# A change to a kernel

A Trainium2 kernel in raw Bass. Each change is traced through the code before it is run; then its result is given, and at the end why.

## The inputs

From the reference program:

~~~python
kernel_name = 'mk_cond_resid_d4_seqx_r2_74f21f'
~~~

The reference program's inputs, by name, type and shape:

~~~text
x: float32 [2, 2048, 512]
cond_1024: float32 [2, 512]
L0_cond_base_layer: float32 [512, 512]
L0_cond_w1: float32 [512, 512]
L0_cond_b1: float32 [512]
L0_cond_w2: float32 [512, 8192]
L0_cond_b2: float32 [8192]
L0_cond_ln_g: float32 [512]
L0_cond_ln_b: float32 [512]
L1_cond_W_ih: float32 [512, 512]
L1_cond_W_hh: float32 [512, 512]
L1_cond_b_ih: float32 [512]
L1_cond_b_hh: float32 [512]
L2_cond_Wx: float32 [512, 2048]
L2_cond_Wh: float32 [512, 2048]
L2_cond_b: float32 [2048]
L3_cond_Wx: float32 [512, 2048]
L3_cond_Wh: float32 [512, 2048]
L3_cond_b: float32 [2048]
~~~

## The kernel

This version passes the check below. Parts that the changes do not touch are left out, as marked.

~~~python
from contextlib import ExitStack
import concourse.bass as bass
from concourse import mybir
F32 = mybir.dt.float32
BF16 = mybir.dt.bfloat16
ALU = mybir.AluOpType
ACT = mybir.ActivationFunctionType
AXX = mybir.AxisListType.X
P = 128
NB = 2
T = 2048
D = 512
NJ = 4
NH = 4
C = 32
RANK = 8
# ... lines 17 to 21 left out
HB = NH * NB
GB = NM * NB
DMA = 16
TILE = 256
NTILE = T // TILE
TCOL = NB * TILE
CH = 16
NCH = T // CH
TOK = NB * CH
QM = NM // 4
QN = QM * C
NS = 2
NMS = NM // NS
SPAN = PARTS * NS * NB
KEEP_WARM = 12
assert TOK == C and CH == 4 * NH
def block_cols(ap, h):
    return ap[:, P * h:P * h + P]
def upper(ap):
    names = " ".join("abcd"[:len(ap.shape) - 2])
    last = f"p {names} (n two) -> p {names} n two"
    return ap.bitcast(BF16).rearrange(last, two=2)[(slice(None),) * len(ap.shape) + (1,)]
def column_tile(nc, pe, out, stationary, moving, j, start, stop, load):
    return pe.add_instruction(mybir.InstMatmult(
        name=nc.get_next_instruction_name(), engine=mybir.EngineType.PE,
        ins=[pe.lower_ap(moving), pe.lower_ap(stationary)], outs=[pe.lower_ap(out)],
        start_tensor_calc=start, stop_tensor_calc=stop, tile_size=(P, C), tile_position=(0, C * j),
        ldweights=None if load else False, bass_skip_group_check=True))
class Memory:
    def __init__(self, nc, ctx):
        self.nc, self.ctx = nc, ctx
    def sb(self, name, shape, dt=F32):
        return self.ctx.enter_context(self.nc.sbuf_tensor(name, shape, dt))
    def ps(self, name):
        return self.ctx.enter_context(self.nc.psum_tensor(name, [P, 512], F32))
    def sem(self, name):
        return self.ctx.enter_context(self.nc.semaphore(name))
def load_blocked(eng, dst, src, sem):
    eng.dma_start(dst, src.rearrange("(h q) n -> q h n", q=P)).then_inc(sem, DMA)
def load_bias(eng, dst, src, sem):
    v = src.rearrange("(m q o) -> q m o", q=P, o=1)
    eng.dma_start(dst.rearrange("p (m o) -> p m o", o=1), v, allow_slow_non_contiguous=True).then_inc(sem, DMA)
GATE_RUNS = ((0, 0, 2), (2, 3, 1), (3, 2, 1))
NRUN = len(GATE_RUNS)
def load_gate_rows(eng, dst, src, sem):
    for to, of, n in GATE_RUNS:
        eng.dma_start(dst[:, D * to:D * (to + n)], src[:, D * of:D * (of + n)]).then_inc(sem, DMA)
def load_gate_blocked(eng, dst, src, sem):
    for to, of, n in GATE_RUNS:
        load_blocked(eng, dst[:, :, D * to:D * (to + n)], src[:, D * of:D * (of + n)], sem)
# ... lines 72 to 84 stand in the diff
        ln_g = m.sb("ln_g", [NB, D])
        ln_b = m.sb("ln_b", [NB, D])
# ... lines 87 to 95 stand in the diff
        whh = m.sb("whh", [P, NH, D])
        whh_t = m.sb("whh_t", [P, NH, D])
        bih_t = m.sb("bih_t", [P, NH])
# ... lines 99 to 125 stand in the diff
                count = [0]
                def done(step, label=None):
                    step.then_inc(s_dve, 1)
                    count[0] += 1
                    if label:
                        V[label] = count[0]
# ... lines 132 to 294 stand in the diff
        self.rows = place[0].rearrange("p (b r d) -> p b r d", b=NB, r=TILE // P)
        self.x_t = [place[1 + i].rearrange("p (h n) -> p h n", h=NH) for i in range(2)]
        self.s_rows, self.s_turn, self.s_copy = (m.sem(f"x_{n}") for n in ("rows", "turn", "copy"))
    def load_rows(self, eng, u):
        for b in range(NB):
            src = self.ins["x"][b, TILE * u:TILE * u + TILE, :].rearrange("(r p) d -> p r d", p=P)
            eng.dma_start(self.rows[:, b, :, :], src).then_inc(self.s_rows, DMA)
    def transpose(self, pe, u, bank, wait_bank=None):
        pe.wait_ge(self.s_rows, (u + 1) * NB * DMA)
        for h in range(NH):
            if wait_bank:
                wait_bank(h)
            for n in range(TCOL // P):
                mm = pe.transpose(bank[h][:, P * n:P * n + P],
                                  block_cols(self.rows[:, n * P // TILE, n % (TILE // P), :], h), self.ident[:, :])
            mm.then_inc(self.s_turn, 1)
    def copy(self, act, u, bank):
        for h in range(NH):
            act.wait_ge(self.s_turn, NH * u + h + 1)
            act.copy(self.x_t[u % 2][:, h, :], bank[h][:, :]).then_inc(self.s_copy, 1)
def front(nc, ins, keep, turn, x1_dram, pool_stream, cut_done, wx2):
    layer, wih_t, hterm = keep["layer"], keep["wih_t"], keep["hterm"]
# ... lines 317 to 329 stand in the diff
        with nc.Block() as block:
            @block.sync
            def _(sp):
                for u in range(2, NTILE):
                    sp.wait_ge(turn.s_turn, NH * u)
                    turn.load_rows(sp, u)
                sp.wait_ge(*cut_done)
                load_gate_blocked(sp, wx2[:, :, :], ins["Wx2"], s_wx)
                sp.wait_ge(s_store, NTILE * DMA)
                sp.wait_ge(s_wx, NRUN * DMA)
            block.gpsimd(pool_stream)
            @block.tensor
            def _(pe):
                for u in range(NTILE):
                    x_t = turn.x_t[u % 2]
                    pe.wait_ge(turn.s_copy, NH * u + NH)
                    for ho in range(NH):
                        to = banks(u, 0)[ho]
                        for b in range(NB):
                            for h in range(NH):
                                mm = pe.matmul(to[:, TILE * b:TILE * b + TILE], block_cols(layer[b][:, h, :], ho),
                                               x_t[:, h, TILE * b:TILE * b + TILE],
                                               start=(h == 0), stop=(h == NH - 1))
# ... lines 353 to 359 stand in the diff
                            pe.wait_ge(s_x0, NH * u + NH)
                        for h in range(NH):
                            mm = pe.matmul(to[:, :], block_cols(wih_t[:, h, :], ho), x0_t[:, h, :],
                                           start=(h == 0), stop=(h == NH - 1))
                        mm.then_inc(s_l1, 1)
            @block.scalar
            def _(act):
                for u in range(NTILE):
                    if u + 1 < NTILE:
                        turn.copy(act, u + 1, banks(u, 1))
                    for h in range(NH):
# ... lines 371 to 377 stand in the diff
                    act.dma_start(x1_dram[:, :, :, TILE * u:TILE * u + TILE], x1_t[:, :, :, :]).then_inc(s_store, DMA)
            @block.vector
            def _(dve):
                for u in range(NTILE):
                    x_t = turn.x_t[u % 2]
                    for h in range(NH):
# ... lines 384 to 398 stand in the diff
def cut_weights(m, source, parts, buffers, name, after=None):
    *raw, rest = buffers
    s_raw = [m.sem(f"{name}_raw{i}") for i in range(2)]
    s_cut = m.sem(f"{name}_cut")
    STEPS = 1 + PARTS * NS
    def by_tile(ap, s):
        return ap.rearrange("p (m s j c) -> p s j m c", m=NMS, s=NS, j=NJ)[:, s]
    def stream(pool):
        def load(h):
            load_gate_rows(pool, raw[h % 2], source[P * h:P * h + P, :], s_raw[h % 2])
        if after:
            pool.wait_ge(*after)
        load(0)
        for h in range(NH):
            w = raw[h % 2]
            if h:
                pool.wait_ge(s_cut, STEPS * h)
            if h + 1 < NH:
                load(h + 1)
            pool.wait_ge(s_raw[h % 2], (h // 2 + 1) * (NRUN * DMA))
# ... lines 419 to 433 left out
class Chunk:
    def __init__(self, v, i):
# ... lines 436 to 440 left out
        self.rows = c is None or 2 <= c <= NCH
# ... lines 442 to 446 left out
    def half(self, d=0):
# ... lines 448 to 451 left out
    def place(self, l, s):
        return divmod(s - LAG * l, CH)
# ... lines 454 to 459 left out
    def sums(self, s):
# ... lines 461 to 464 left out
        return [(l, d, *divmod(n, NH)) for l, d, n in found if self.number is None or 0 <= self.number + d < NCH]
# ... lines 466 to 468 left out
        before = Chunk(self.v, self.i - 1)
        return [(l, d - 1, q) for l, d, q, h in before.sums(CH - 1) if h == NH - 1]
def recurrence(nc, ins, keep, x1_dram, out):
    cond_t = keep["cond_t"]
    PAIR = (L2, L3)
    with ExitStack() as ctx:
        m = Memory(nc, ctx)
        wh = [keep["wh2"], keep["wh3"]]
        wx = [keep["wx2"], keep["wx3"]]
        bias = keep["bias_all"]
# ... lines 479 to 482 left out
        y_rows = m.sb("y_rows", [P, 2, NH * C])
        turned = [m.sb(f"turned{l}", [P, 2, QM, TOK]) for l in PAIR]
        xp = [keep["xp"][:, 2 * CH * GB * l:2 * CH * GB * (l + 1)].rearrange("p (i t n) -> p i t n", i=2, n=GB)
              for l in PAIR]
        gates_t = [m.sb(f"gates_t{l}", [P, NMS, NS * NB + C]) for l in PAIR]
        pre = [m.sb(f"pre{l}", [P, GB]) for l in PAIR]
        sig = [m.sb(f"sig{l}", [P, 3 * HB]) for l in PAIR]
        gc = [m.sb(f"gc{l}", [P, 2 * HB]) for l in PAIR]
        prod = [m.sb(f"prod{l}", [P, 2 * HB]) for l in PAIR]
        tanh_c = [m.sb(f"tanh_c{l}", [P, HB]) for l in PAIR]
        state = [m.sb(f"state{l}", [P, NH, SPAN + NB * (NS - 1)]) for l in PAIR]
        gates = [m.ps(f"gates{l}") for l in PAIR]
        proj = [[m.ps(f"proj{l}_{i}") for i in range(2)] for l in PAIR]
        unused = m.ps("runused")
        names = ("mm", "xp", "trans", "pre", "pre_o", "g", "prod", "c", "tanh", "h", "r1", "r2", "res",
                 "proj", "turn", "ready")
        S = [{n: m.sem(f"r{l}_{n}") for n in names} for l in PAIR]
# ... lines 500 to 504 left out
        s_out = [m.sem(f"r_out{i}") for i in range(2)]
        OUT = NJ * NB * DMA
        def part(st, k):
            first = NS * NB * k + NB * (NS - 1)
            return st[:, :, first:first + NB]
        def placed(st, h, s):
            first = NB * (NS - 1 - s)
            return upper(st[:, h:h + 1, first:first + SPAN]).rearrange("p o n -> p (o n)")
        def load_x1(eng, dst, slot, chunk, sem):
            eng.dma_start(dst[:, slot], x1_dram[:, :, :, bass.ds(chunk * CH, CH)]).then_inc(sem[slot], DMA)
# ... lines 515 to 522 left out
        with nc.Block() as block:
# ... lines 524 to 530 left out
            def _(dve):
                for l in PAIR:
# ... lines 533 to 538 left out
                    dve.tensor_copy(part(st, 0), cond_t[:, :, :]).then_inc(s_init, 1)
# ... lines 540 to 543 left out
        with nc.Block() as block:
            @block.sync
            def _(sp):
                def store(d, t):
                    sp.wait_ge(s_yr, t.at(d + 1))
                    i = t.slot(d)
                    for j in range(NJ):
                        for b in range(NB):
                            first = C * j + CH * b
                            to = out[b, bass.ds(t.at(d) * CH, CH), :].rearrange("t (h j c) -> j t h c", j=NJ, c=C)[j]
                            sp.dma_start(to, y_rows[first:first + CH, i, :].rearrange("t (h c) -> t h c", c=C)
                                         ).then_inc(s_out[i], DMA)
# ... lines 556 to 564 left out
                for i in range(2):
                    sp.sem_inc(s_out[i], OUT)
                chunks(sp, emit)
                store(-2, Chunk(0, NCH + 1))
                for i in range(2):
                    sp.wait_ge(s_out[i], (NCH // 2 + 1) * OUT)
            @block.tensor
            def _(pe):
                def matmuls(l):
                    w = wh[l][:, :, :, :, :, :, :].rearrange("p h k j s m c -> p h k j s (m c)")
                    for h in range(NH):
                        for s in range(NS):
                            for k in range(PARTS):
                                for j in range(NJ):
                                    mm = column_tile(nc, pe, gates[l][C * j:C * j + SPAN, 0:NMS * C],
# ... lines 580 to 584 left out
                def project(l, t, d, q, h):
                    if h == 0:
                        if q == 0 and l == L2:
                            pe.wait_ge(s_x1p[t.slot(d)], (t.half(d) + 1) * DMA)
                        if q == 0 and l == L3:
                            pe.wait_ge(S[L2]["res"], t.at(d + 1) * CH + 1)
                        if t.reused(d, q):
                            pe.wait_ge(S[l]["turn"], t.quarters(d, q) - 2)
# ... lines 593 to 595 left out
                    for j in range(NJ):
                        mm = pe.matmul(proj[l][q % 2][C * j:C * j + C, 0:QN], tokens, w[:, j, QM * q:QM * q + QM, :],
                                       start=(h == 0), stop=(h == NH - 1),
                                       tile_position=(0, C * j), skip_group_check=True)
                    if h == NH - 1:
                        mm.then_inc(S[l]["proj"], 1)
                def keep_warm():
                    for k in range(KEEP_WARM):
                        for j in range(NJ):
                            pe.matmul(unused[C * j:C * j + 24, 0:P], wh[L2][:, 0, 0, j, 0, 0, 0:24],
                                      wh[L2][:, 0, 0, j, 0, 0:P // C, :].rearrange("p m c -> p (m c)"),
                                      start=True, stop=True, tile_position=(0, C * j), skip_group_check=True)
                def emit(t):
                    for s in range(t.steps):
                        layers, sums = t.layers(s), t.sums(s)
                        if t.number == 1 and s == 0:
                            pe.wait_ge(s_wx3, NRUN * DMA)
                        for l in layers:
                            pe.wait_ge(S[l]["r2"], t.count(l, s))
                            matmuls(l).then_inc(S[l]["mm"], 1)
# ... lines 616 to 619 left out
                for n in range(CH + AHEAD):
                    project(L2, Chunk(0, 0), n // CH, *divmod(n % CH, NH))
                chunks(pe, emit)
            @block.scalar
            def _(act):
                def emit(t):
                    for s in range(t.steps):
                        for l in t.layers(s):
# ... lines 628 to 630 left out
                            act.copy(gates_t[l][:, :, 0:NS * NB], xp[l][:, t.slot(d), i, :].rearrange(
# ... lines 632 to 634 left out
                            act.activation(sig[l][:, 0:2 * HB], pre[l][:, 0:2 * HB], ACT.Sigmoid)
                            act.activation(gc[l][:, 0:HB], pre[l][:, 2 * HB:3 * HB], ACT.Tanh).then_inc(S[l]["g"], 1)
                            act.wait_ge(S[l]["pre_o"], n)
                            act.activation(sig[l][:, 2 * HB:], pre[l][:, 3 * HB:], ACT.Sigmoid)
                            act.wait_ge(S[l]["c"], n)
                            act.activation(tanh_c[l][:, :], gc[l][:, HB:], ACT.Tanh).then_inc(S[l]["tanh"], 1)
                chunks(act, emit)
            @block.gpsimd
            def _(pool):
                def residual(l, t, s):
                    d, i = t.place(l, s)
                    dst = x2[:, t.slot(d, X2)] if l == L2 else y[:, t.slot(d)]
                    src = x1r[:, t.slot(d)] if l == L2 else x2[:, t.slot(d, X2)]
                    pool.wait_ge(S[l]["r2"], t.count(l, s) + 1)
                    pool.tensor_tensor(dst[:, :, :, i:i + 1], src[:, :, :, i:i + 1],
                                       part(state[l], 0).rearrange("p h (b o) -> p h b o", o=1),
                                       ALU.add).then_inc(S[l]["res"], 1)
                def add_bias(l, t, d, q):
                    pool.wait_ge(S[l]["turn"], t.quarters(d, q))
                    to = xp[l][:, t.slot(d), :, NB * QM * q:NB * QM * q + NB * QM]
                    pool.tensor_tensor(to.rearrange("p t (m b) -> p m b t", b=NB),
                                       turned[l][:, q % 2, :, :].rearrange("p m (b t) -> p m b t", b=NB),
                                       bias[l][:, QM * q:QM * q + QM, :].rearrange("p m (b t) -> p m b t", b=NB),
                                       ALU.add).then_inc(S[l]["ready"], 1)
                def emit(t):
                    for s in range(t.steps):
                        layers = t.layers(s)
                        for l in layers:
                            if l == L2 and s == 0:
                                pool.wait_ge(s_x1r[t.slot()], (t.half() + 1) * DMA)
# ... lines 665 to 674 left out
            def _(dve):
                def turn(l, t, d, q):
# ... lines 677 to 680 left out
                    dve.transpose(turned[l][:, q % 2, :, :],
                                  proj[l][q % 2][:, 0:QN].rearrange("p (m c) -> p m c", c=C)).then_inc(S[l]["turn"], 1)
                def turn_rows(t, d):
                    i = t.slot(d)
                    dve.wait_ge(S[L3]["res"], t.at(d + 1) * CH + 1)
                    dve.wait_ge(s_out[i], (t.half(d) + 1) * OUT)
                    dve.transpose(y_rows[:, i, :], y[:, i, :, :, :].rearrange("p h b t -> p (h b t)")).then_inc(s_yr, 1)
                def between(l, t, s):
                    if l == t.layers(s)[0]:
                        for x in t.done_before(s):
                            turn(x[0], t, *x[1:])
                        if t.rows and s == LAG - CH + 1:
                            turn_rows(t, -2)
                def emit(t):
                    for step in range(t.steps):
                        for l in t.layers(step):
                            s = S[l]
                            st = state[l]
                            n = t.count(l, step)
# ... lines 700 to 704 left out
                            dve.wait_ge(s["mm"], n)
                            dve.transpose(gates_t[l][:, :, NS * NB:],
                                          gates[l][:, 0:NMS * C].rearrange("p (m c) -> p m c", c=C)
                                          ).then_inc(s["trans"], 1)
                            dve.wait_ge(s["trans"], n)
                            dve.tensor_reduce(sums[:, 0:ifg], terms[:, 0:ifg], AXX, ALU.add).then_inc(s["pre"], 1)
                            dve.tensor_reduce(sums[:, ifg:], terms[:, ifg:], AXX, ALU.add).then_inc(s["pre_o"], 1)
                            between(l, t, step)
                            dve.wait_ge(s["res"], n)
                            dve.wait_ge(s["g"], n)
                            dve.tensor_tensor(prod[l][:, :], sig[l][:, 0:2 * HB], gc[l][:, :],
                                              ALU.mult).then_inc(s["prod"], 1)
                            dve.wait_ge(s["prod"], n)
                            dve.tensor_tensor(gc[l][:, HB:], prod[l][:, 0:HB], prod[l][:, HB:],
                                              ALU.add).then_inc(s["c"], 1)
                            dve.wait_ge(s["tanh"], n)
                            dve.tensor_tensor(part(st, 0), sig[l][:, 2 * HB:].rearrange("p (h b) -> p h b", h=NH),
                                              tanh_c[l][:, :].rearrange("p (h b) -> p h b", h=NH),
                                              ALU.mult).then_inc(s["h"], 1)
                            dve.wait_ge(s["h"], n)
                            dve.tensor_tensor(part(st, 1), part(st, 0), upper(part(st, 0)),
                                              ALU.subtract).then_inc(s["r1"], 1)
                            dve.wait_ge(s["r1"], n)
                            dve.tensor_tensor(part(st, 2), part(st, 1), upper(part(st, 1)),
                                              ALU.subtract).then_inc(s["r2"], 1)
                dve.sem_inc(S[L2]["r2"], 1)
                dve.sem_inc(S[L3]["r2"], 1)
                for q in range(4):
                    turn(L2, Chunk(0, 0), 0, q)
                chunks(dve, emit)
# ... lines 735 to 741 stand in the diff
            "ident": m.sb("ident", [P, P]),
            "cond_t": m.sb("cond_t", [P, NH, NB]),
            "hterm": m.sb("hterm", [P, NH, NB]),
            "bias": [m.sb("bias2", [P, NM]), m.sb("bias3", [P, NM])],
            "bias_all": [m.sb(f"bias_all{l}", [P, NM, TOK]) for l in range(2)],
        }
        area = [m.sb(f"area{i}", [P, NH * D])[:, :] for i in range(3)]
        keep["layer"] = [area[b].rearrange("p (h d) -> p h d", h=NH) for b in range(NB)]
# ... lines 750 to 758 stand in the diff
        buffers = [keep["wx2"][:, i, :] for i in range(3)]
        cut2, cut2_done = cut_weights(m, ins["Wh2"], keep["wh2"], buffers, "wh2")
        cut3, cut3_done = cut_weights(m, ins["Wh3"], keep["wh3"], buffers, "wh3", after=cut2_done)
        s_bias = m.sem("f_bias")
        def pool_stream(pool):
            for l in range(2):
                pool.memset(keep["bias_all"][l][:, :, :], 0.0).then_inc(s_bias, 1)
            pool.wait_ge(s_bias, 2)
            for l in range(2):
                for mblk in range(NM):
                    cols = keep["bias_all"][l][:, mblk, :]
                    pool.tensor_scalar(cols, cols, keep["bias"][l][:, mblk:mblk + 1], None, ALU.add).then_inc(s_bias, 1)
            cut2(pool)
            cut3(pool)
        front(nc, ins, keep, turn, x1_dram, pool_stream, cut3_done, keep["wx2"])
        recurrence(nc, ins, keep, x1_dram, out)
NAMES = {
    "x": "x", "cond": "cond_1024", "base": "L0_cond_base_layer", "w1": "L0_cond_w1", "b1": "L0_cond_b1",
    "w2": "L0_cond_w2", "b2": "L0_cond_b2", "ln_g": "L0_cond_ln_g", "ln_b": "L0_cond_ln_b",
    "W_ih": "L1_cond_W_ih", "W_hh": "L1_cond_W_hh", "b_ih": "L1_cond_b_ih", "b_hh": "L1_cond_b_hh",
    "Wx2": "L2_cond_Wx", "Wh2": "L2_cond_Wh", "b_l2": "L2_cond_b",
    "Wx3": "L3_cond_Wx", "Wh3": "L3_cond_Wh", "b_l3": "L3_cond_b",
}
def kernel(**inputs):
# ... lines 783 to 786 left out
    arrays, ins = {}, {}
    for short, name in NAMES.items():
        a = np.ascontiguousarray(inputs[name])
        arrays[f"in_{short}"] = a
        ins[short] = nc.dram_tensor(f"in_{short}", a.shape, mybir.dt.from_np(a.dtype), kind="ExternalInput").ap()
    out = nc.dram_tensor("out", (NB, T, D), F32, kind="ExternalOutput").ap()
    build(nc, ins, out)
    result = run_bass_kernel_spmd(nc, [arrays], core_ids=[0])
    return result.results[0]["out"]
~~~

## The check

Each version is built for the chip and then run in the instruction-level simulator with its race detector on. The run must end, and the outputs must be finite and agree with the reference within bounds. A version can fail by a data race, a semaphore race, a deadlock, NaN or inf, wrong values, a read of memory that it has not written, or a refusal by the build. The simulator fills memory that was never written with NaN and refuses most reads of bytes that still belong to an earlier tile.

## Change 1, to the kernel above

~~~diff
--- before.py
+++ after.py
@@ -72,13 +72,15 @@
 def load_gate_bias(eng, dst, src, sem):
     for to, of, n in GATE_RUNS:
         load_bias(eng, dst[:, NH * to:NH * (to + n)], src[D * of:D * (of + n)], sem)
-def condition(nc, ins, keep, turn, xw_dram):
+def condition(nc, ins, keep, turn):
     ident, cond_t, layer, wih_t, hterm = keep["ident"], keep["cond_t"], keep["layer"], keep["wih_t"], keep["hterm"]
     W2N = 1024
     NPIECE = 2 * D * RANK // W2N
     NW2 = 4
-    WC = W2N // NJ
-    ND = WC // RANK
+    NI = RANK // NJ
+    ND = W2N // RANK
+    HALF = NPIECE // 2
+    ORDER = [*range(HALF, NPIECE), *range(HALF)]
     with ExitStack() as ctx:
         m = Memory(nc, ctx)
         cond = m.sb("cond", [NB, D])
@@ -87,9 +89,14 @@
         centred = m.sb("centred", [NB, D])
         square = m.sb("square", [NB, D])
         stat = m.sb("stat", [NB, 8])
+        ahead = m.sb("ahead", [NB, 3])
         ae = m.sb("ae", [NB, D])
-        ae_t = m.sb("ae_t", [P, NH, NB])
-        hid_t = m.sb("hid_t", [P, NH, C])
+        cond_p = m.sb("cond_p", [P, NH, C])
+        ae_p = m.sb("ae_p", [P, NH, C])
+        hid_p = m.sb("hid_p", [P, NI, NH, C])
+        select = m.sb("select", [P, NPIECE, NI, C])
+        mask = m.sb("mask", [P, NB])
+        rows = [m.sb(f"rows{i}", [P, P]) for i in range(2)]
         w1 = m.sb("w1", [P, NH, D])
         b1_t = m.sb("b1_t", [P, NH])
         wih = m.sb("wih", [P, NH, D])
@@ -99,27 +106,36 @@
         bhh_t = m.sb("bhh_t", [P, NH])
         base = m.sb("base", [P, NH, D])
         w2 = [m.sb(f"w2_{i}", [P, NH, W2N]) for i in range(NW2)]
-        b2 = m.sb("b2", [P, NPIECE, WC])
-        xw = m.sb("xw", [P, NPIECE, RANK, ND])
-        xab = m.sb("xab", [RANK, NB, 2 * D])
-        bank = [m.ps(f"cbank{i}") for i in range(6)]
+        b2 = m.sb("b2", [P, W2N])
+        xa = m.sb("xa", [P, NB, D])
+        xb = m.sb("xb", [P, D])
+        bank = [m.ps(f"cbank{i}") for i in range(4)]
+        factor = [m.ps(f"cfactor{i}") for i in range(2)]
+        by_row = m.ps("cby_row")
         small = m.ps("csmall")
+        s_cond = m.sem("c_cond")
         s_ln = m.sem("c_ln")
         s_w1 = m.sem("c_w1")
-        s_wt = m.sem("c_wt")
+        s_whh, s_wih = m.sem("c_whh"), m.sem("c_wih")
         s_bias = m.sem("c_bias")
         s_base = m.sem("c_base")
         s_w2 = [m.sem(f"c_w2_{i}") for i in range(NW2)]
         s_b2 = m.sem("c_b2")
-        s_out = m.sem("c_out")
-        s_back = m.sem("c_back")
-        s_pool = m.sem("c_pool")
+        s_zero, s_ident, s_select = m.sem("c_zero"), m.sem("c_ident"), m.sem("c_select")
         s_dve = m.sem("c_dve")
-        s_act = m.sem("c_act")
-        s_pe = m.sem("c_pe")
-        J_COND, J_AE, J_HID, J_TR, J_TERM, J_XW = 1, 2, 3, 4, 12, 13
-        J_LAYER = J_XW + NPIECE
+        s_sqrt, s_gelu = m.sem("c_sqrt"), m.sem("c_gelu")
+        s_whh_t, s_wih_t = m.sem("c_whh_t"), m.sem("c_wih_t")
+        s_cond_t, s_ae_t, s_hid_r, s_hid_t = (m.sem(f"c_{n}") for n in ("cond_t", "ae_t", "hid_r", "hid_t"))
+        s_turn, s_term_r, s_term_t = m.sem("c_turn"), m.sem("c_term_r"), m.sem("c_term_t")
+        s_xw, s_layer, s_factor = m.sem("c_xw"), m.sem("c_layer"), m.sem("c_factor")
+        s_made = m.sem("c_made")
+        ZERO = 6
+        NBIAS = 2 + 2 * NRUN
         V = {}
+        def by_rank(ap, i, j):
+            return ap.rearrange("p (d r) -> p r d", r=RANK)[:, NJ * i + j, :]
+        def of_piece(n):
+            return slice(ND * (n % HALF), ND * (n % HALF) + ND)
         with nc.Block() as block:
             @block.vector
             def _(dve):
@@ -132,163 +148,193 @@
                 def chained(step, label=None):
                     done(step, label)
                     dve.wait_ge(s_dve, count[0])
-                dve.wait_ge(s_ln, 5 * DMA)
+                dve.wait_ge(s_cond, DMA)
                 chained(dve.tensor_reduce(stat[:, 0:1], cond[:, :], AXX, ALU.add))
                 chained(dve.tensor_scalar(stat[:, 1:2], stat[:, 0:1], 1.0 / D, None, ALU.mult))
                 chained(dve.tensor_scalar(centred[:, :], cond[:, :], stat[:, 1:2], None, ALU.subtract))
                 chained(dve.tensor_tensor(square[:, :], centred[:, :], centred[:, :], ALU.mult))
                 chained(dve.tensor_reduce(stat[:, 7:8], square[:, :], AXX, ALU.add))
                 chained(dve.tensor_scalar(stat[:, 2:3], stat[:, 7:8], 1.0 / D, EPS, ALU.mult, ALU.add), "variance")
-                dve.wait_ge(s_act, 1)
+                dve.wait_ge(s_sqrt, 1)
                 chained(dve.reciprocal(stat[:, 4:5], stat[:, 3:4]))
                 chained(dve.tensor_tensor(stat[:, 5:6], stat[:, 4:5], stat[:, 4:5], ALU.mult))
                 chained(dve.tensor_tensor(stat[:, 6:7], stat[:, 5:6], stat[:, 2:3], ALU.mult))
                 chained(dve.tensor_scalar(stat[:, 5:6], stat[:, 6:7], -0.5, 1.5, ALU.mult, ALU.add))
                 chained(dve.tensor_tensor(stat[:, 6:7], stat[:, 5:6], stat[:, 4:5], ALU.mult))
                 chained(dve.tensor_scalar(centred[:, :], centred[:, :], stat[:, 6:7], None, ALU.mult))
+                dve.wait_ge(s_ln, 2 * NB * DMA)
                 chained(dve.tensor_tensor(square[:, :], centred[:, :], ln_g[:, :], ALU.mult))
-                chained(dve.tensor_tensor(ae[:, :], square[:, :], ln_b[:, :], ALU.add))
-                dve.wait_ge(s_pe, J_COND)
-                done(dve.tensor_copy(cond_t[:, :, :], small[:, 0:HB].rearrange("p (h b) -> p h b", h=NH)), "cond_t")
-                dve.wait_ge(s_pe, J_AE)
-                done(dve.tensor_copy(ae_t[:, :, :], small[:, 16:16 + HB].rearrange("p (h b) -> p h b", h=NH)), "ae_t")
-                for k in range(8):
-                    to = (whh_t if k < 4 else wih_t)[:, k % 4, :]
-                    dve.wait_ge(s_pe, J_TR + k)
-                    done(dve.tensor_copy(to, bank[k % 4][:, :]), f"turned{k}")
-                dve.wait_ge(s_pe, J_TERM)
-                dve.wait_ge(s_bias, (2 + 2 * NRUN) * DMA)
+                chained(dve.tensor_tensor(ae[:, :], square[:, :], ln_b[:, :], ALU.add), "ae")
+                dve.wait_ge(s_zero, ZERO)
+                dve.wait_ge(s_ae_t, 1)
+                done(dve.tensor_copy(ae_p[:, :, 0:NB], small[:, 16:16 + HB].rearrange("p (h b) -> p h b", h=NH)), "ae_p")
+                dve.wait_ge(s_cond_t, 1)
+                for to in (cond_t[:, :, :], cond_p[:, :, 0:NB]):
+                    done(dve.tensor_copy(to, small[:, 0:HB].rearrange("p (h b) -> p h b", h=NH)), "cond_t")
+                dve.wait_ge(s_hid_r, 1)
+                done(dve.tensor_copy(rows[0][:, :], by_row[:, 0:P]), "hid_r")
+                dve.wait_ge(s_ident, 2)
+                done(dve.tensor_reduce(mask[:, :], ident[:, :].rearrange("p (k b) -> p b k", b=NB), AXX, ALU.add), "mask")
+                dve.wait_ge(s_gelu, NH)
+                done(dve.tensor_copy(hid_p[:, 1, :, NB:2 * NB], hid_p[:, 0, :, 0:NB]), "hid_p")
+                def second(k):
+                    dve.wait_ge(s_xw, k + 1)
+                    done(dve.tensor_copy(xb[:, of_piece(ORDER[k])], factor[1][:, of_piece(ORDER[k])]), f"xb{k}")
+                second(0)
+                second(1)
+                dve.wait_ge(s_term_r, 1)
+                done(dve.tensor_copy(rows[1][:, :], by_row[:, P:2 * P]), "term_r")
+                second(2)
+                dve.wait_ge(s_term_t, 1)
+                dve.wait_ge(s_bias, NBIAS * DMA)
                 for h in range(NH):
-                    done(dve.tensor_scalar(hterm[:, h, :], small[:, 64 + NB * h:64 + NB * h + NB],
+                    done(dve.tensor_scalar(hterm[:, h, :], small[:, 2 * P + C * h:2 * P + C * h + NB],
                                            bhh_t[:, h:h + 1], bih_t[:, h:h + 1], ALU.add, ALU.add))
-                dve.wait_ge(s_b2, NJ * NB * DMA)
-                for n in range(NPIECE):
-                    dve.wait_ge(s_pe, J_XW + n)
-                    done(dve.tensor_tensor(xw[:, n, :, :], bank[4 + n % 2][:, 0:WC].rearrange("p (d r) -> p r d", r=RANK),
-                                           b2[:, n, :].rearrange("p (d r) -> p r d", r=RANK), ALU.add), f"xw{n}")
-                dve.wait_ge(s_base, DMA)
-                for k in range(NB * NH):
-                    b, h = divmod(k, NH)
-                    dve.wait_ge(s_pe, J_LAYER + k)
-                    done(dve.tensor_tensor(layer[b][:, h, :], bank[k % 4][:, :], base[:, h, :], ALU.add), f"layer{k}")
+                second(3)
+                dve.wait_ge(s_dve, V["mask"])
+                for k in range(HALF, NPIECE):
+                    n = ORDER[k]
+                    dve.wait_ge(s_xw, k + 1)
+                    for b in range(NB):
+                        step = dve.tensor_scalar(xa[:, b, of_piece(n)], factor[0][:, of_piece(n)], mask[:, b:b + 1],
+                                                 None, ALU.mult)
+                        step.then_inc(s_factor, 1)
+                    if k == HALF:
+                        dve.wait_ge(s_base, DMA)
+                    for b in range(NB):
+                        dve.wait_ge(s_layer, NB * n + b + 1)
+                        dve.tensor_tensor(layer[b][:, n, :], bank[(NB * n + b) % 4][:, :], base[:, n, :],
+                                          ALU.add).then_inc(s_made, 1)
             @block.sync
             def _(sp):
-                sp.dma_start(cond[:, :], ins["cond"]).then_inc(s_ln, DMA)
+                sp.dma_start(cond[:, :], ins["cond"]).then_inc(s_cond, DMA)
+                load_blocked(sp, w1[:, :, :], ins["w1"], s_w1)
                 for dst, src in ((ln_g, ins["ln_g"]), (ln_b, ins["ln_b"])):
                     for b in range(NB):
                         sp.dma_start(dst[b:b + 1, :], src.rearrange("(o d) -> o d", o=1)).then_inc(s_ln, DMA)
-                load_blocked(sp, w1[:, :, :], ins["w1"], s_w1)
                 load_bias(sp, b1_t[:, :], ins["b1"], s_w1)
-                sp.dma_start(whh[:, :, :], ins["W_hh"].rearrange("(a p) i -> p a i", p=P)).then_inc(s_wt, DMA)
-                sp.dma_start(wih[:, :, :], ins["W_ih"].rearrange("(a p) i -> p a i", p=P)).then_inc(s_wt, DMA)
-                load_bias(sp, bih_t[:, :], ins["b_ih"], s_bias)
-                load_bias(sp, bhh_t[:, :], ins["b_hh"], s_bias)
-                load_gate_bias(sp, keep["bias"][0][:, :], ins["b_l2"], s_bias)
-                load_gate_bias(sp, keep["bias"][1][:, :], ins["b_l3"], s_bias)
-                sp.wait_ge(s_pool, 3)
-                for j in range(NJ):
-                    for b in range(NB):
-                        src = ins["b2"].rearrange("(o n j i) -> j o n i", o=1, n=NPIECE, j=NJ)[j]
-                        sp.dma_start(b2[C * j + b:C * j + b + 1, :, :], src).then_inc(s_b2, DMA)
-                load_blocked(sp, base[:, :, :], ins["base"], s_base)
-                turn.load_rows(sp, 0)
+                sp.wait_ge(s_zero, ZERO)
+                sp.dma_start(b2[0:NPIECE, :], ins["b2"].rearrange("(n i) -> n i", i=W2N)).then_inc(s_b2, DMA)
+                for k, n in enumerate(ORDER):
+                    if k >= NW2:
+                        sp.wait_ge(s_xw, k - NW2 + 1)
+                    load_blocked(sp, w2[k % NW2][:, :, :], ins["w2"][:, W2N * n:W2N * n + W2N], s_w2[k % NW2])
                 sp.wait_ge(turn.s_turn, NH)
                 turn.load_rows(sp, 1)
-                for half in range(2):
-                    first, end = NPIECE // 2 * half, NPIECE // 2 * (half + 1)
-                    sp.wait_ge(s_dve, V[f"xw{end - 1}"])
-                    for b in range(NB):
-                        for j in range(NJ):
-                            to = xw_dram[b:b + 1, :, :].rearrange("o r (n j d) -> j o n r d", n=NPIECE, j=NJ)[j]
-                            sp.dma_start(to[:, first:end], xw[C * j + b:C * j + b + 1, first:end, :, :]).then_inc(s_out, DMA)
-                    sp.wait_ge(s_out, NB * NJ * (half + 1) * DMA)
-                    cols = slice(D * half, D * half + D)
-                    sp.dma_start(xab[:, :, cols], xw_dram.rearrange("b r n -> r b n")[:, :, cols]).then_inc(s_back, DMA)
-                sp.wait_ge(s_bias, (2 + 2 * NRUN) * DMA)
-                sp.wait_ge(s_back, 2 * DMA)
             @block.gpsimd
             def _(pool):
-                pool.memset(ident[:, :], 0.0).then_inc(s_pool, 1)
-                pool.memset(hid_t[:, :, :], 0.0).then_inc(s_pool, 1)
-                pool.memset(b2[:, :, :], 0.0).then_inc(s_pool, 1)
-                pool.wait_ge(s_pool, 3)
+                pool.memset(ident[:, :], 0.0).then_inc(s_ident, 1)
+                pool.memset(ahead[:, :], 1.0).then_inc(s_zero, 1)
+                pool.wait_ge(s_ident, 1)
                 pool.affine_select(out=ident[:, :], in_=ident[:, :], compare_op=ALU.not_equal, fill=1.0,
-                                   base=0, pattern=[[-1, P]], channel_multiplier=1).then_inc(s_pool, 1)
+                                   base=0, pattern=[[-1, P]], channel_multiplier=1).then_inc(s_ident, 1)
+                for zero in (cond_p[:, :, :], ae_p[:, :, :], hid_p[:, :, :, :], select[:, :, :, :], b2[:, :]):
+                    pool.memset(zero, 0.0).then_inc(s_zero, 1)
+                pool.wait_ge(s_w1, 2 * DMA)
+                pool.dma_start(whh[:, :, :], ins["W_hh"].rearrange("(a p) i -> p a i", p=P)).then_inc(s_whh, DMA)
+                pool.dma_start(wih[:, :, :], ins["W_ih"].rearrange("(a p) i -> p a i", p=P)).then_inc(s_wih, DMA)
+                pool.wait_ge(s_zero, ZERO)
+                pool.wait_ge(s_ident, 2)
+                for i in range(NI):
+                    for b in range(NB):
+                        pool.tensor_copy(select[:, :, i, NB * i + b], ident[:, 0:NPIECE]).then_inc(s_select, 1)
+                load_bias(pool, bih_t[:, :], ins["b_ih"], s_bias)
+                load_bias(pool, bhh_t[:, :], ins["b_hh"], s_bias)
+                load_gate_bias(pool, keep["bias"][0][:, :], ins["b_l2"], s_bias)
+                load_gate_bias(pool, keep["bias"][1][:, :], ins["b_l3"], s_bias)
+                load_blocked(pool, base[:, :, :], ins["base"], s_base)
+                turn.load_rows(pool, 0)
             @block.scalar
             def _(act):
-                for n in range(NPIECE):
-                    if n == 1:
-                        act.wait_ge(s_w1, 2 * DMA)
-                    if n == NW2:
-                        act.wait_ge(s_dve, V["variance"])
-                        act.activation(stat[:, 3:4], stat[:, 2:3], ACT.Sqrt).then_inc(s_act, 1)
-                        act.wait_ge(s_pool, 4)
-                        act.wait_ge(s_w1, 2 * DMA)
-                        act.wait_ge(s_pe, J_HID)
-                        for h in range(NH):
-                            act.activation(hid_t[:, h, 0:NB], small[:, 32 + NB * h:32 + NB * h + NB], ACT.Gelu,
-                                           bias=b1_t[:, h:h + 1]).then_inc(s_act, 1)
-                    if n >= NW2:
-                        act.wait_ge(s_pe, J_XW + n - NW2)
-                    load_blocked(act, w2[n % NW2][:, :, :], ins["w2"][:, W2N * n:W2N * n + W2N], s_w2[n % NW2])
+                act.wait_ge(s_zero, 1)
+                act.activation(ahead[:, 1:2], ahead[:, 0:1], ACT.Sqrt)
+                act.wait_ge(s_dve, V["variance"])
+                act.activation(stat[:, 3:4], stat[:, 2:3], ACT.Sqrt).then_inc(s_sqrt, 1)
+                act.activation(ahead[:, 2:3], ahead[:, 0:1], ACT.Gelu)
+                act.wait_ge(s_zero, ZERO)
+                act.wait_ge(s_w1, 2 * DMA)
+                act.wait_ge(s_hid_t, 1)
+                for h in range(NH):
+                    act.activation(hid_p[:, 0, h, 0:NB], small[:, P + C * h:P + C * h + NB], ACT.Gelu,
+                                   bias=b1_t[:, h:h + 1]).then_inc(s_gelu, 1)
+                for k in range(4):
+                    act.wait_ge(s_turn, k + 1)
+                    act.copy(whh_t[:, k, :], bank[k][:, :]).then_inc(s_whh_t, 1)
+                for k in range(4):
+                    act.wait_ge(s_turn, 4 + k + 1)
+                    act.copy(wih_t[:, k, :], bank[k][:, :]).then_inc(s_wih_t, 1)
                 turn.copy(act, 0, bank)
             @block.tensor
             def _(pe):
-                pe.wait_ge(s_pool, 4)
-                pe.wait_ge(s_ln, 5 * DMA)
+                def turned(rows, k):
+                    for a in range(4):
+                        mm = pe.transpose(bank[k][:, P * a:P * a + P], block_cols(rows[:, a, :], k), ident[:, :])
+                    mm.then_inc(s_turn, 1)
+                def rows_by_tile(out, columns, moving):
+                    for h in range(NH):
+                        for j in range(NJ):
+                            mm = pe.matmul(out[C * j:C * j + C, :], columns[:, h, :], block_cols(moving[:, h, :], j),
+                                           start=(h == 0), stop=(h == NH - 1),
+                                           tile_position=(0, C * j), skip_group_check=True)
+                    return mm
+                def product(k):
+                    n = ORDER[k]
+                    pe.wait_ge(s_w2[k % NW2], (k // NW2 + 1) * DMA)
+                    to = factor[1 - k // HALF][:, of_piece(n)]
+                    for i in range(NI):
+                        for h in range(1 + NH):
+                            for j in range(NJ):
+                                columns = hid_p[:, i, h - 1, :] if h else select[:, n, i, :]
+                                moving = by_rank(w2[k % NW2][:, h - 1, :] if h else b2[:, :], i, j)
+                                mm = pe.matmul(to[C * j:C * j + C, :], columns, moving,
+                                               start=(i == 0 and h == 0), stop=(i == NI - 1 and h == NH),
+                                               tile_position=(0, C * j), skip_group_check=True)
+                    mm.then_inc(s_xw, 1)
+                pe.wait_ge(s_ident, 2)
+                pe.wait_ge(s_cond, DMA)
                 for h in range(NH):
                     mm = pe.transpose(small[:, NB * h:NB * h + NB], block_cols(cond[:, :], h), ident[0:NB, 0:NB])
-                mm.then_inc(s_pe, 1)
-                pe.wait_ge(s_dve, V["cond_t"])
+                mm.then_inc(s_cond_t, 1)
+                pe.wait_ge(s_dve, V["ae"])
                 for h in range(NH):
                     mm = pe.transpose(small[:, 16 + NB * h:16 + NB * h + NB], block_cols(ae[:, :], h),
                                       ident[0:NB, 0:NB])
-                mm.then_inc(s_pe, 1)
-                pe.wait_ge(s_dve, V["ae_t"])
+                mm.then_inc(s_ae_t, 1)
                 pe.wait_ge(s_w1, 2 * DMA)
-                for ho in range(NH):
-                    for h in range(NH):
-                        mm = pe.matmul(small[:, 32 + NB * ho:32 + NB * ho + NB], block_cols(w1[:, h, :], ho),
-                                       ae_t[:, h, :], start=(h == 0), stop=(h == NH - 1))
-                mm.then_inc(s_pe, 1)
-                pe.wait_ge(s_wt, 2 * DMA)
-                for k in range(8):
-                    if k >= 4:
-                        pe.wait_ge(s_dve, V[f"turned{k - 4}"])
-                    rows = whh if k < 4 else wih
-                    for a in range(4):
-                        mm = pe.transpose(bank[k % 4][:, P * a:P * a + P], block_cols(rows[:, a, :], k % 4),
-                                          ident[:, :])
-                    mm.then_inc(s_pe, 1)
-                pe.wait_ge(s_dve, V["turned7"])
-                pe.wait_ge(s_act, 1 + NH)
-                for ho in range(NH):
-                    for h in range(NH):
-                        mm = pe.matmul(small[:, 64 + NB * ho:64 + NB * ho + NB], block_cols(whh_t[:, h, :], ho),
-                                       cond_t[:, h, :], start=(h == 0), stop=(h == NH - 1))
-                mm.then_inc(s_pe, 1)
-                for n in range(NPIECE):
-                    if n == NW2:
-                        pe.wait_ge(s_dve, V["turned7"])
-                        turn.transpose(pe, 0, bank)
-                    pe.wait_ge(s_w2[n % NW2], (n // NW2 + 1) * DMA)
-                    if n >= 2:
-                        pe.wait_ge(s_dve, V[f"xw{n - 2}"])
-                    for h in range(NH):
-                        for j in range(NJ):
-                            mm = pe.matmul(bank[4 + n % 2][C * j:C * j + C, 0:WC], hid_t[:, h, :],
-                                           w2[n % NW2][:, h, WC * j:WC * j + WC],
-                                           start=(h == 0), stop=(h == NH - 1),
-                                           tile_position=(0, C * j), skip_group_check=True)
-                    mm.then_inc(s_pe, 1)
+                pe.wait_ge(s_dve, V["ae_p"])
+                rows_by_tile(by_row[:, 0:P], ae_p, w1).then_inc(s_hid_r, 1)
+                pe.wait_ge(s_dve, V["hid_r"])
+                pe.transpose(small[:, P:2 * P], rows[0][:, :], ident[:, :]).then_inc(s_hid_t, 1)
+                pe.wait_ge(s_whh, DMA)
+                for k in range(4):
+                    turned(whh, k)
+                pe.wait_ge(s_b2, DMA)
+                pe.wait_ge(s_select, NI * NB)
+                pe.wait_ge(s_dve, V["hid_p"])
+                product(0)
+                pe.wait_ge(s_wih, DMA)
+                for k in range(4):
+                    pe.wait_ge(s_whh_t, k + 1)
+                    turned(wih, k)
+                product(1)
+                rows_by_tile(by_row[:, P:2 * P], cond_p, whh_t).then_inc(s_term_r, 1)
+                product(2)
+                pe.wait_ge(s_dve, V["term_r"])
+                pe.transpose(small[:, 2 * P:3 * P], rows[1][:, :], ident[:, :]).then_inc(s_term_t, 1)
+                pe.wait_ge(s_wih_t, 4)
+                turn.transpose(pe, 0, bank)
+                product(3)
+                pe.wait_ge(s_dve, V["xb3"])
                 pe.wait_ge(turn.s_copy, NH)
-                pe.wait_ge(s_back, 2 * DMA)
-                for k in range(NB * NH):
-                    b, h = divmod(k, NH)
-                    if k >= 4:
-                        pe.wait_ge(s_dve, V[f"layer{k - 4}"])
-                    pe.matmul(bank[k % 4][:, :], block_cols(xab[:, b, 0:D], h), xab[:, b, D:2 * D],
-                              start=True, stop=True).then_inc(s_pe, 1)
+                for k in range(HALF, NPIECE):
+                    n = ORDER[k]
+                    product(k)
+                    for b in range(NB):
+                        pe.wait_ge(s_factor, NB * n + b + 1)
+                        if NB * n + b >= 4:
+                            pe.wait_ge(s_made, NB * n + b - 3)
+                        pe.matmul(bank[(NB * n + b) % 4][:, :], xa[:, b, of_piece(n)], xb[:, :],
+                                  start=True, stop=True).then_inc(s_layer, 1)
 class RowsTurned:
     def __init__(self, m, ins, place, ident):
         self.ins, self.ident = ins, ident
@@ -317,13 +363,12 @@
     with ExitStack() as ctx:
         m = Memory(nc, ctx)
         x0_t = m.sb("x0_t", [P, NH, TCOL])
-        sum_t = tanh_t = keep["sum_t"].rearrange("p (h n) -> p h n", h=NH)
         x1_t = m.sb("x1_t", [P, NH, NB, TILE])
         sets = [[m.ps(f"pbank{i}{h}") for h in range(NH)] for i in range(2)]
         s_wx = m.sem("p_wx")
         s_store = m.sem("p_store")
         s_l0, s_l1 = m.sem("p_l0"), m.sem("p_l1")
-        s_sum, s_x0, s_x1 = m.sem("p_sum"), m.sem("p_x0"), m.sem("p_x1")
+        s_x0, s_x1 = m.sem("p_x0"), m.sem("p_x1")
         s_tanh = m.sem("p_tanh")
         def banks(u, job):
             return sets[(3 * u + job) % 2]
@@ -353,7 +398,7 @@
                         mm.then_inc(s_l0, 1)
                     if u + 1 < NTILE:
                         turn.transpose(pe, u + 1, banks(u, 1),
-                                       (lambda h: pe.wait_ge(s_tanh, NH * (u - 1) + h + 1)) if u else None)
+                                       (lambda h: pe.wait_ge(s_x1, NH * (u - 1) + h + 1)) if u else None)
                     for ho in range(NH):
                         to = banks(u, 2)[ho]
                         if ho == 0:
@@ -371,7 +416,7 @@
                         act.wait_ge(s_l1, NH * u + h + 1)
                         for b in range(NB):
                             cols = slice(TILE * b, TILE * b + TILE)
-                            step = act.activation(tanh_t[:, h, cols], banks(u, 2)[h][:, cols], ACT.Tanh,
+                            step = act.activation(banks(u, 2)[h][:, cols], banks(u, 2)[h][:, cols], ACT.Tanh,
                                                   bias=hterm[:, h, b:b + 1])
                         step.then_inc(s_tanh, 1)
                     act.wait_ge(s_x1, NH * u + NH)
@@ -384,15 +429,14 @@
                         if u:
                             dve.wait_ge(s_x1, NH * (u - 1) + h + 1)
                         dve.wait_ge(s_l0, NH * u + h + 1)
-                        dve.tensor_tensor(sum_t[:, h, :], banks(u, 0)[h][:, :], x_t[:, h, :], ALU.add).then_inc(s_sum, 1)
-                        dve.wait_ge(s_sum, NH * u + h + 1)
-                        dve.tensor_tensor(x0_t[:, h, :], sum_t[:, h, :], x_t[:, h, :], ALU.add).then_inc(s_x0, 1)
+                        dve.scalar_tensor_tensor(x0_t[:, h, :], x_t[:, h, :], 2.0, banks(u, 0)[h][:, :],
+                                                 ALU.mult, ALU.add).then_inc(s_x0, 1)
                     if u:
                         dve.wait_ge(s_store, u * DMA)
                     for h in range(NH):
                         dve.wait_ge(s_tanh, NH * u + h + 1)
                         dve.tensor_tensor(x1_t[:, h, :, :], x0_t[:, h, :].rearrange("p (b t) -> p b t", b=NB),
-                                          tanh_t[:, h, :].rearrange("p (b t) -> p b t", b=NB),
+                                          banks(u, 2)[h][:, :].rearrange("p (b t) -> p b t", b=NB),
                                           ALU.add).then_inc(s_x1, 1)
 def recurrent_weights(m, name):
     return m.sb(name, [P, NH, PARTS, NJ, NS, NMS, C], BF16)
@@ -735,7 +779,6 @@
                 turn_rows(Chunk(0, NCH + 1), -2)
 def build(nc, ins, out):
     x1_dram = nc.dram_tensor("x1_t_all", [P, NH, NB, T], F32, kind="Internal").ap()
-    xw_dram = nc.dram_tensor("xw_ranks", [NB, RANK, 2 * D], F32, kind="Internal").ap()
     with ExitStack() as ctx:
         m = Memory(nc, ctx)
         keep = {
@@ -750,9 +793,8 @@
         keep["xp"] = area[0]
         keep["wih_t"] = area[2].rearrange("p (h d) -> p h d", h=NH)
         keep["wx3"] = m.sb("wx3", [P, NH, NG * D])
-        keep["sum_t"] = keep["wx3"][:, 3, :]
         turn = RowsTurned(m, ins, [keep["wx3"][:, i, :] for i in range(3)], keep["ident"])
-        condition(nc, ins, keep, turn, xw_dram)
+        condition(nc, ins, keep, turn)
         keep["wh2"] = recurrent_weights(m, "wh2")
         keep["wh3"] = recurrent_weights(m, "wh3")
         keep["wx2"] = m.sb("wx2", [P, NH, NG * D])
~~~

### Trace

1. Hunks in order.
- `condition` head: drops `xw_dram`; NPIECE = 8, NI = 2, ND = 128, HALF = 4, ORDER = [4,5,6,7,0,1,2,3].
- SBUF: adds `ahead`, `cond_p`, `ae_p`, `hid_p`, `select`, `mask`, `rows`.
- Adds `xa`, `xb`, reshapes `b2`; PSUM becomes `bank[0..3]`, `factor[0..1]`, `by_row`, `small`; new semaphores, ZERO = 6, NBIAS = 8.
- Five engine streams of `condition` rewritten.
- `front`: `sum_t`, `s_sum` removed; transposes wait on `s_x1`; Tanh in place in PSUM; fused `scalar_tensor_tensor`; the x1 add reads PSUM.
- `build`: `xw_dram`, `keep["sum_t"]` removed.

2. Space. PSUM: 4+2+1+1 = 8 banks, the full count, and it fits. SBUF in `condition`: `b2` and `xw` (8 KiB each) and `xab` (8 KiB) give way to `b2` 4, `xa` 4, `xb` 2, `select` 2, `rows` 1, padded tiles 2 KiB, so it shrinks.

3. Semaphore counts. `s_zero`: `ahead` plus five memsets = 6 = ZERO. ACT's `wait_ge(s_zero, 1)` relies on the first increment being the `ahead` memset; all come from one engine's compute stream, `ahead` issued first. `s_w1`: two DMAs, 32. `s_ln`: 4 DMAs, `2 * NB * DMA` = 64. `s_bias`: 2+3+3 = 8. `s_select`: 4 = NI·NB. `s_w2[k % 4]`: loads k = 4..7 follow `s_xw ≥ k-3`, so one DMA per semaphore is in flight. All totals agree.

4. `small`, first uses. Is a PE write concurrent with a DVE read? PE writes columns 0:8 (`s_cond_t`), then 16:24 (`s_ae_t`). DVE reads only after `s_ae_t`: the `ae_p` copy, then two `cond_t` copies. PE's next write, `small[:, P:2 * P]`, follows `V["hid_r"]`, whose `s_dve` count lies above both `cond_t` copies. That count closes it.

5. `small`, later uses. ACT's Gelu reads follow `s_hid_t`. The write `small[:, 2 * P:3 * P]` comes after PE's wait on `V["hid_p"]`, which follows `s_gelu ≥ 4`. The `hterm` reads follow `s_term_t`, and PE never writes `small` again.

6. `by_row`. Columns 0:128 are read by DVE after `s_hid_r`; PE waits on `V["hid_r"]` before any second write. The second `rows_by_tile` reads `whh_t`, complete since the `turned(wih, k)` loop waited for `s_whh_t ≥ 4`, and `cond_p`, covered by `V["hid_r"]`. Ordered on both sides.

7. `bank[0..3]`. `turned(wih, k)` waits `s_whh_t ≥ k+1`; `turn.transpose(pe, 0, bank)` waits `s_wih_t ≥ 4`; layer matmuls follow `turn.s_copy ≥ 4`. Index NB·n+b runs 0..7; index 4 waits `s_made ≥ 1` (add 0 read bank 0), index 7 waits `s_made ≥ 4` (bank 3). Each reuse has its wait.

8. `factor[0]`, k = 4..7. Product 4 writes columns 0:128. DVE reads after `s_xw ≥ 5`, twice, raising `s_factor` to 2. PE runs `pe.wait_ge(s_factor, NB * n + b + 1)` for 1 and 2 before product 5 is issued; k = 6 waits 5, 6 before product 7. Writes and reads of this bank alternate strictly.

9. `factor[1]`, k = 0..3. `to = factor[1 - k // HALF][:, of_piece(n)]`: k = 0,1,2,3 gives n = 4,5,6,7, bank `factor[1]`, columns 0:128, 128:256, 256:384, 384:512, with j = 0..3 covering all four quadrants. The reader is `second(k)`: `dve.wait_ge(s_xw, k + 1)`, then `tensor_copy(xb[...], factor[1][:, of_piece(ORDER[k])])` over all 128 partitions. Is `second(0)` finished before product 1 writes? Between `product(0)` and `product(1)` PE waits on `s_wih`, `s_whh_t ≥ 1..4` and `s_w2[1]`. `s_wih` comes from a Pool DMA, `s_whh_t` from ACT copies gated by `s_turn`, `s_w2[1]` from an SP load without a wait (k < NW2). The last `s_dve` value PE has seen is `V["hid_p"]`, counted before `xb0`. Nothing links `xb0` to product 1.

10. Remaining pairs on `factor[1]`. `second(1)` starts at `s_xw ≥ 2`; PE then issues `rows_by_tile(by_row[:, P:2 * P], ...)` and `product(2)`, whose only wait is `s_w2[2]`. With that load landed, 16 matmuls separate the increment from the first write of columns 256:384, while DVE reads 128:256. `second(2)` follows the `term_r` copy; PE waits `V["term_r"]`, which is counted before `xb2`, then `s_wih_t`, `s_rows`, and issues `product(3)`. `xb2` is again unordered. Only `pe.wait_ge(s_dve, V["xb3"])` names an `xb` label, after all four products. The bytes are disjoint, but the Trainium skill, "PSUM — Partial Sum Buffer", states that a TensorE write and a VectorE read on one bank and quadrant collide even on disjoint columns, and that PSUM is to be guarded by bank. The removed `pe.wait_ge(s_dve, V[f"xw{n - 2}"])` with alternating banks 4 and 5 gave that guard. Three unordered write/read pairs on one bank result.

11. Accumulation flags. `start=(i == 0 and h == 0)` for each j opens a group in its own quadrant; nine more matmuls add. Clearing bits leaves earlier pieces' data in place, so values in other columns survive.

12. Values. Partition 32j + 2i + b holds rank 4i+j for batch b: `select[:, n, i, NB*i+b]` picks row n of `b2`, `hid_p[:, 1, :, 2:4]` copies the hidden columns. `mask[p, b]` is 1 where p mod 2 = b, so `xa[:, b]` keeps batch b and the product with `xb` sums 8 ranks; unused partitions are zero. After the transpose `small[q, P + 32j + b]` is hidden unit 128j+q, matching the Gelu slice. The arithmetic agrees with the old layout.

13. First writes. `b2` is zeroed (`s_zero`) before SP's DMA into rows 0:8; `cond_p`, `ae_p` zeroed before DVE's copies; `hid_p` before ACT's Gelu; `select` before Pool's copies. `mask` is read after `wait_ge(s_dve, V["mask"])`. `xa` columns differ per piece. `xb` is complete at `xb3`.

14. Deadlock. SP load k = 4 needs `s_xw ≥ 1`, k = 7 needs 4; product 3 needs `turn.transpose`, fed by Pool's `load_rows(pool, 0)`, which waits on nothing from PE. DVE's `s_layer` wait follows its own `s_factor` increments. No cycle forms.

15. `front`. `banks(u, 1)` = set (3u+1) mod 2 equals `banks(u-1, 2)` = (3u-1) mod 2; its last reader is now the x1 add, and the new wait is `s_x1 ≥ 4(u-1)+h+1`. ACT's in-place Tanh precedes DVE through `s_tanh`. `banks(u, 2)` shares a set with `banks(u, 0)`, guarded by `s_x0 ≥ 4u+4`. Each DVE instruction has one PSUM tensor input, and the PSUM write is fp32. 2x + bank equals the old sum. These hunks hold.

16. Weighing. One fault stands: `product(1)`, `product(2)` and `product(3)` write `factor[1]` with no wait on `xb0`, `xb1`, `xb2`, which read the same bank and quadrants. The missing order is present on every schedule and lies in `condition`, before `front`. Counts, values and space close. The forecast is a PSUM bank conflict reported as a data race; the version would pass only if the detector judged bytes or actual overlap in time and found none.

Verdict before the run: it fails with a data race (chance of passing: 35 in 100).

### Result

The version failed with a data race.

~~~text
PsumBankConflict: PSUM bank conflict (core 0): DVE READ(cfactor1) and the earlier PE WRITE(cfactor1) both use PSUM bank 5, partitions 0-31, and nothing orders them: the earlier instruction is PE instruction #98 and engine DVE is only synchronized with PE instructions through #81.
Prior Instruction I-354 :  PE Matmult wait:S[c_w2_1]>=16 out=[dt.float32@cfactor1_set+128:[[512, 32], [1, 128]]] in=[dt.float32@b2_set:[[1024, 128], [8, 128]], dt.float32@select_set+320:[[512, 128], [1, 32]]] start_tensor_calc=True stop_tensor_calc=False tile_size=(128, 32) tile_position=(0, 0) 
Current Instruction I-96 : DVE TensorCopy wait:S[c_xw]>=1 out=[dt.float32@xb_set:[[512, 128], [1, 128]]] in=[dt.float32@cfactor1_set:[[512, 128], [1, 128]]]  update:S[c_dve]++1
~~~

## Trying a fix

Steps 9 and 10 found this fault: I-96 is `second(0)`, waiting only for `c_xw` >= 1, and I-354 is the `product(1)` write at `cfactor1` column 128. Products 1, 2 and 3 each need a wait for the preceding `xb` copy; `product` is their common place.

~~~diff
--- before.py
+++ after.py
@@ -280,4 +280,6 @@
                 def product(k):
                     n = ORDER[k]
+                    if 0 < k < HALF:
+                        pe.wait_ge(s_dve, V[f"xb{k - 1}"])
                     pe.wait_ge(s_w2[k % NW2], (k // NW2 + 1) * DMA)
                     to = factor[1 - k // HALF][:, of_piece(n)]
~~~

Each write to `factor[1]` after the first now follows the copy of the piece before it, so reads and writes alternate. Each copy `xb0` to `xb2` depends only on PE work issued before its new wait, including `term_r` for `xb2`, so no cycle forms. No count or space changes. The remaining risk is another fault in the rewritten `condition` or `front` that the first one hid. Chance of passing: 82 in 100.

The patched version stopped with an error in the simulator.

~~~text
RuntimeError: Attempt to update semaphore #100 x_rows but it's being used by a software dma
~~~

### A second try, on top of the first

The conflict on `cfactor1` is gone, and another fault that it hid now shows: a second kind of queue updates `x_rows`. Change 1 moved `turn.load_rows` for tile 0 to Pool, whose DMAs use software descriptor generation, and that claims `s_rows`. SP issues `turn.load_rows(sp, 1)` and, in `front`, all later tiles; those hardware-generated DMAs increment the same semaphore and are refused. The line at fault is `turn.load_rows(pool, 0)`. This repair puts all tiles on one kind of queue: tile 0 returns to SP. It has to be issued before SP waits for `s_xw` >= 4, since product 3 follows the transposes of tile 0; the point after the first four `w2` loads satisfies this. In the printed lines no other DMA semaphore mixes Pool and SP.

~~~diff
--- before.py
+++ after.py
@@ -217,4 +217,6 @@
                 sp.dma_start(b2[0:NPIECE, :], ins["b2"].rearrange("(n i) -> n i", i=W2N)).then_inc(s_b2, DMA)
                 for k, n in enumerate(ORDER):
+                    if k == NW2:
+                        turn.load_rows(sp, 0)
                     if k >= NW2:
                         sp.wait_ge(s_xw, k - NW2 + 1)
@@ -244,5 +246,4 @@
                 load_gate_bias(pool, keep["bias"][1][:, :], ins["b_l3"], s_bias)
                 load_blocked(pool, base[:, :, :], ins["base"], s_base)
-                turn.load_rows(pool, 0)
             @block.scalar
             def _(act):
~~~

All increments of `s_rows` now come from SP. Tile 0 is issued before the first `s_xw` wait, so the transposes cannot starve and product 3 can finish. Tile 1 still waits for `s_turn` >= 4, after PE's count of 32 for tile 0. Space and totals do not change. What remains is a third fault in the layer products or in `front`, which the stopped run may not have reached. Chance of passing: 83 in 100.

The patched version passed the check.

The run confirms both patches together; the first had a run without the second, the second none alone, and the patched version was not run on a chip. The patch cures both faults. It gives up overlap between a product and the preceding `xb` copy, which one shared bank forbids, and Pool's load of tile 0. The waits could equally stand before the calls `product(1)`, `product(2)` and `product(3)`.

## Why change 1 failed

Rule, from the message and the Trainium skill, "PSUM — Partial Sum Buffer" (they agree): two engines on one bank and quadrant must be ordered, even on disjoint columns. The original kernel alternated `bank[4 + n % 2]` behind `pe.wait_ge(s_dve, V[f"xw{n - 2}"])`; the change dropped both.

On a chip (not run), an overlap in time would raise `PSUM_COLLISION` and could give `xb` wrong data, by that page.

The trace in hindsight. Step 9 decided it: "Nothing links `xb0` to product 1" is the pair reported, and step 10 supplied the bank rule. Step 10's "Three unordered write/read pairs" is false: there are four, since `product(2)` is also unordered with `xb0`; PE has no `s_dve` wait between `V["hid_p"]` and `V["term_r"]`. The other three pairs are not reported, and the patched version orders them all.

Step 16's "One fault stands" is false as well. Step 3 added up semaphore totals without asking which queue makes each increment, and step 14 took `load_rows(pool, 0)` as a sound source for the transposes; the simulator refused `x_rows`.

The doubt of step 16 is settled: the detector judges bank and quadrant by synchronization, not by bytes or actual overlap.

To carry over. When successive matmul groups are packed into different columns of one PSUM bank while another engine copies out earlier groups, check that every write and every copy on the same bank and quadrant are ordered, in either direction. Disjoint columns give no protection. When a DMA moves to another engine, check also that no other kind of queue increments its semaphore.
